# Two gated cross-attention and feed-forward layers over eight batch pairs

A Trainium2 kernel in raw Bass, and a series of changes to it. Each change is traced through the code, then its result is given.

The kernel pushes eight pairs of batch rows through a software pipeline: in step t part A attends for pair t, while B, Cc and D carry pairs t-1, t-2 and t-3 through the later layers. PE does the matmuls and transposes into the PSUM tensors `scores`, `bank_a`, `bank_b`, `gen`, `g6` and `g7`. ACT copies, makes the high parts of split operands and exponentiates; DVE takes maxima, sums, residuals and layer-norm applications; Pool adds pairs of probabilities and forms reciprocal standard deviations; SP loads and stores. All buffers are fixed and reused every step. Within the steps the engines are ordered by counting semaphores, most of whose thresholds are computed from t.

## The inputs

The reference program's inputs, by name, type and shape:

~~~text
x: float32 [16, 64, 512]
ctx_4096: float32 [16, 64, 512]
g_xattn: float32 [2]
g_ffn: float32 [2]
L0_xattn_Wq: float32 [64, 64]
L0_xattn_bq: float32 [64]
L0_xattn_Wk: float32 [64, 64]
L0_xattn_bk: float32 [64]
L0_xattn_Wv: float32 [64, 64]
L0_xattn_bv: float32 [64]
L0_ffn_gate: float32 [8, 16]
L0_ffn_kernel: float32 [512, 512]
L0_ffn_bias: float32 [512]
L0_ffn_lora_A: float32 [16, 32, 512]
L0_ffn_lora_B: float32 [16, 512, 32]
L0_ffn_lora_A_shared: float32 [32, 512]
L0_ffn_lora_B_shared: float32 [512, 32]
L1_xattn_Wq: float32 [64, 64]
L1_xattn_bq: float32 [64]
L1_xattn_Wk: float32 [64, 64]
L1_xattn_bk: float32 [64]
L1_xattn_Wv: float32 [64, 64]
L1_xattn_bv: float32 [64]
L1_xattn_Wo: float32 [64, 64]
L1_xattn_bo: float32 [64]
L1_ffn_quantized_weights: int8 [512, 512]
L1_ffn_scale_values: float32 [4096, 1]
L1_ffn_bias: float32 [512]
~~~

## The kernel

This version passes the check below. Parts that the changes do not touch are left out, as marked.

~~~python
from contextlib import ExitStack
import concourse.bass as bass
from concourse import mybir
F32 = mybir.dt.float32
F32R = mybir.dt.float32r
I8 = mybir.dt.int8
I32 = mybir.dt.int32
ALU = mybir.AluOpType
ACT = mybir.ActivationFunctionType
AX = mybir.AxisListType
P = 128
C = 64
T = 512
NB = 16
PAIRS = NB * C // P
KC = T // P
H = 8
E = T // H
NL, R = 16, 32
QB_ = 64
EPS = 1e-5
Q1 = C + 1
def flamingo_two_layers(nc, a, out):
    with ExitStack() as ctx:
        def sb(name, shape, dt=F32):
            return ctx.enter_context(nc.sbuf_tensor(name, shape, dt))
        def ps(name, shape):
            return ctx.enter_context(nc.psum_tensor(name, shape, F32))
        def sem(name):
            return ctx.enter_context(nc.semaphore(name))
# ... lines 31 to 180 left out
        qb_lo_done = sem("qb_lo_done")
        nat_ready = sem("nat_ready")
        max_done = sem("max_done")
        row_ready = sem("row_ready")
        row_done = sem("row_done")
        tr_ready = sem("tr_ready")
        exp_done = sem("exp_done")
        v0_ready = sem("v0_ready")
        v0_done = sem("v0_done")
        num_ready = sem("num_ready")
        numer_done = sem("numer_done")
        half_done = sem("half_done")
        last_half_done = sem("last_half_done")
        sum_done = sem("sum_done")
        den_ready = sem("den_ready")
        denom_done = sem("denom_done")
        recip_done = sem("recip_done")
        att_done = sem("att_done")
        x1_done = sem("x1_done")
        k1_ready = sem("k1_ready")
        k1_done = sem("k1_done")
        pn_done = sem("pn_done")
        v1_ready = sem("v1_ready")
        v1_done = sem("v1_done")
        xt_ready = sem("xt_ready")
# ... lines 206 to 237 left out
        def rows_of(dram, p):
            return dram[bass.ds(p * P, P), :]
        def whole(ap):
            return ap.rearrange("p a b -> p (a b)")
        def tail_ffn1(p):
            return (scores[1][:, 0, :], scores[0][:, 1, :], scores[0][:, 0, :])[p - PAIRS + 3]
        def ffn0_bank(A):
            return g7 if A else g6
        def low_rank_bank(A):
            return g6 if A else g7
        block = ctx.enter_context(nc.Block())
        def passed(eng):
            eng.sem_inc(waits_passed, 1)
# ... lines 251 to 261 left out
        def _(sp):
            def load_ctx2(p):
                for k in range(2):
                    sp.dma_start(ctx2[C * k:C * k + C],
                                 rows_of(c_rows, p).rearrange("(b c) t -> c b t", b=2)).then_inc(ctx2_in, 16)
            def store(p):
                sp.wait_ge(x4_done, p + 1)
                sp.dma_start(rows_of(o_rows, p), x4[:]).then_inc(stored, 16)
            def before():
# ... lines 271 to 275 left out
                for k in range(2):
                    half = slice(C * k, C * k + C)
                    sp.dma_start(diag[half, V0, half], a["L0_xattn_Wv"]).then_inc(w_v0, 16)
                    sp.dma_start(bv0_col[half, :], a["L0_xattn_bv"].unsqueeze(1)).then_inc(w_v0, 16)
                sp.dma_start(gate_t[:], a["L0_ffn_gate"].rearrange("b n -> n b"), allow_slow_non_contiguous=True).then_inc(w_lora_a, 16)
                sp.dma_start(lora_a[:], a["L0_ffn_lora_A"].rearrange("(c n) r i -> (n r) c i", n=4)).then_inc(w_lora_a, 16)
# ... lines 282 to 298 left out
                sp.dma_start(kern[:], a["L0_ffn_kernel"].rearrange("(k p) o -> p k o", p=P)).then_inc(w_kern, 16)
            def step(t, A, B, Cc, D, last=False):
                if A:
                    if B:
# ... lines 303 to 325 left out
        def _(act):
            def before():
                for k in range(2):
                    act.dma_start(wq_twice[:, k, :], a["L0_xattn_Wq"]).then_inc(w_m, 16)
                act.dma_start(wk_bk[:, 0:C], a["L0_xattn_Wk"]).then_inc(w_m, 16)
                act.dma_start(wk_bk[:, C:Q1], a["L0_xattn_bk"].unsqueeze(1)).then_inc(w_m, 16)
                act.dma_start(bq0[:], a["L0_xattn_bq"].unsqueeze(1)).then_inc(w_m, 16)
                split_ctx_b(0)
                split_ctx_a(0)
                act.wait_ge(w_gates, 16 * N_GATES)
                nc.scalar.activation(tg[:], gates[:], ACT.Tanh).then_inc(tg_done, 1)
            def effective_a(k):
                act.wait_ge(ae_ready, k + 1)
                nc.scalar.activation(ae_hi[:, :, k, :], gen[:, k % 2, 0:PAIRS * R].rearrange("p (b r) -> p b r", b=PAIRS),
                                     ACT.Copy).then_inc(ae_hi_done, 1)
            def shared_a():
                act.wait_ge(sh_ready, 1)
                nc.scalar.activation(low_a_hi[:, :, R:2 * R], g6[:, 0:P].rearrange("p (k r) -> p k r", k=KC),
                                     ACT.Copy).then_inc(ae_hi_done, 1)
            def turned_w1(k):
                act.wait_ge(w1_ready, k + 1)
                nc.scalar.activation(w1_hi[:, k, :], scores[1][:, k % 2, :], ACT.Copy).then_inc(w1_hi_done, 1)
            def effective_b(q):
                act.wait_ge(be_ready, 1)
                nc.scalar.activation(low_b[0:R].rearrange("r b (a m q) -> r (b a) m q", a=PAIRS, q=4)[:, :, :, q],
                                     gen[R * q:R * q + R].rearrange("r g (m x) -> r x (g m)", x=C),
                                     ACT.Copy).then_inc(be_done, 1)
            def take_denominator(t):
                act.wait_ge(den_ready, t + 1)
                nc.scalar.activation(denom[:], bank_b[:], ACT.Copy).then_inc(denom_done, 1)
            def split_ctx_b(p):
                act.wait_ge(ctx2_in, p * 32 + 32)
                if not (isinstance(p, int) and p == 0):
                    act.wait_ge(tr_ready, p * 4)
                nc.scalar.activation(cb[:], ctx2[:], ACT.Copy).then_inc(cb_hi_done, 1)
            def split_ctx_a(p):
                nc.scalar.activation(ca[0:C], ctx2[0:C], ACT.Copy).then_inc(ca_done, 1)
            def exponentials(t, b, g):
                act.wait_ge(tr_ready, t * 4 + (2 * b + g + 1))
                nc.scalar.activation(prob[:, b, 2 * g:2 * g + 2, :], scores[g][:], ACT.Exp).then_inc(exp_done, 1)
            def step(t, A, B, Cc, D, last=False):
                first = isinstance(t, int) and t == 0
                if A:
                    for b in range(2):
                        act.wait_ge(qk_ready, t * 2 + (b + 1))
                        if isinstance(t, int) and t == 0:
                            act.wait_ge(m_done, 2)
                        nc.scalar.activation(qa[:, b, :], (bank_a, bank_b)[b][0:Q1, :], ACT.Identity,
                                             bias=qk_bias[:]).then_inc(qa_done, 1)
                if D:
                    act.wait_ge(f1_ready, t - 2)
                    nc.scalar.activation(ffn1_gated[:], g7, ACT.Copy, scale=tg[:, GF1:GF1 + 1]).then_inc(gated_done, 1)
                if B:
                    act.wait_ge(xt_ready, t)
                    nc.scalar.activation(whole(xt_hi[:]), g6, ACT.Copy).then_inc(xt_hi_done, 1)
                if A:
                    for b in range(2):
                        act.wait_ge(qa_done, t * 2 + (b + 1))
                        nc.scalar.activation(qb[0:C, b, :], qa[0:C, b, :].bitcast(F32), ACT.Copy).then_inc(qb_hi_done, 1)
                if isinstance(t, int) and t == 1:
                    act.wait_ge(sh_done, 1)
                    nc.scalar.activation(low_b[R:2 * R, PAIRS // 2:],
                                         share_bt[R:2 * R, :].unsqueeze(1).broadcast_to([R, PAIRS // 2, T]),
                                         ACT.Copy).then_inc(low_b_done, 1)
                if B:
                    act.wait_ge(low_ready, t)
                    nc.scalar.activation(low[0:C, :], low_rank_bank(A)[0:C, 0:P], ACT.Copy).then_inc(low_done, 1)
                if first:
                    effective_a(0)
                if A:
                    exponentials(t, 0, 0)
                    act.wait_ge(v0_ready, t + 1)
                    nc.scalar.activation(whole(v0[:]), bank_a[:], ACT.Copy).then_inc(v0_done, 1)
                if first:
                    effective_a(1)
                if A:
                    exponentials(t, 0, 1)
                if Cc:
                    act.wait_ge(yt_ready, t - 1)
                    nc.scalar.activation(whole(yt_hi[:]), g7, ACT.Copy).then_inc(yt_hi_done, 1)
                if A:
                    exponentials(t, 1, 0)
                    exponentials(t, 1, 1)
                if first:
                    effective_a(2)
                    act.wait_ge(w_kern, 16)
                    nc.scalar.activation(kern_hi[:], kern[:], ACT.Copy).then_inc(kern_hi_done, 1)
                    turned_w1(0)
                    turned_w1(1)
# ... lines 415 to 429 left out
                if B:
                    act.wait_ge(pt_ready, t)
                    pt = gen[0:E].rearrange("e g (h d) -> e (g h) d", d=P)
                    for b in range(2):
                        nc.scalar.activation(prob1t[C * b:C * b + C], pt[:, :, C * b:C * b + C],
                                             ACT.Copy).then_inc(pt_done, 1)
                if A:
                    act.wait_ge(num_ready, t + 1)
                    nc.scalar.activation(numer[:], bank_a[:], ACT.Copy).then_inc(numer_done, 1)
                if B:
                    act.wait_ge(o1_ready, t)
                    nc.scalar.activation(heads[:], g6, ACT.Copy).then_inc(heads_done, 1)
                if A:
                    if first:
                        act.wait_ge(w_attn1, 16 * N_ATTN1)
                    act.wait_ge(v1_ready, t + 1)
                    nc.scalar.activation(v1[:], scores[0][:, 1, :], ACT.Identity, bias=bv1_col[:]).then_inc(v1_done, 1)
                if first:
                    effective_b(2)
# ... lines 449 to 451 left out
        def _(pe):
            mm = nc.tensor.matmul
            def before():
                pe.wait_ge(w_m, 16 * N_M)
                mm(bank_a[:, 0:Q1], whole(wq_twice[:]), wk_bk[:], start=True, stop=True).then_inc(m_ready, 1)
                mm(bank_b[0:Q1, 0:1], wk_bk[:], bq0[:], start=True, stop=True).then_inc(m_ready, 1)
            def gate_and_wv0():
# ... lines 459 to 467 left out
            def turn_diag():
                pe.wait_ge(w_attn1, 16 * N_ATTN1)
                for n in (WQ, WK, WV, WO):
                    last = nc.tensor.transpose(g7[:, (n - 1) * P:n * P], diag[:, n, :], ident[:])
                last.then_inc(diag_ready, 1)
            def effective_a(k):
                if k == 0:
                    pe.wait_ge(mix_done, 2)
                    pe.wait_ge(diag_done, 1)
                elif k == 1:
                    pe.wait_ge(diag_done, 5)
                else:
                    pe.wait_ge(ae_lo_done, k - 1)
                for c in range(KC):
                    last = mm(gen[:, k % 2, 0:PAIRS * R], lora_a[:, c, k * P:k * P + P],
                              mix_a[:, c * PAIRS:(c + 1) * PAIRS, :].rearrange("p b r -> p (b r)"),
                              start=(c == 0), stop=(c == KC - 1))
                last.then_inc(ae_ready, 1)
            def shared():
                pe.wait_ge(ae_lo_done, 3)
                for k in range(KC):
                    last = nc.tensor.transpose(g6[:, k * R:k * R + R], share_a[:, k * P:k * P + P], ident[0:R, 0:R])
                last.then_inc(sh_ready, 1)
                pe.wait_ge(w_lora_b, 16 * N_LORA_B)
                pe.wait_ge(ae_lo_done, 4)
                for k in range(KC):
                    last = nc.tensor.transpose(g7[0:R, k * P:k * P + P], share_b[:, k, :], ident[:])
                last.then_inc(sh_ready, 1)
            def turn_w1(k):
                pe.wait_ge(w1_deq_done, KC)
                if k < 2:
                    pe.wait_ge(exp_done, 4)
                else:
                    pe.wait_ge(w1_lo_done, k - 1)
                for o in range(KC):
                    last = nc.tensor.transpose(scores[1][:, k % 2, o * P:o * P + P], w1_deq[:, o, k * P:k * P + P], ident[:])
                last.then_inc(w1_ready, 1)
# ... lines 505 to 512 left out
            def make_qk(t):
                pe.wait_ge(cb_lo_done, t + 1)
                pe.wait_ge(ca_done, t + 1)
                if isinstance(t, int) and t == 0:
                    pe.wait_ge(m_done, 3)
                else:
                    pe.wait_ge(numer_done, t)
                    pe.wait_ge(denom_done, t)
                for b in range(2):
                    to = (bank_a, bank_b)[b][0:Q1, :]
                    mm(to, m_hi[:], cb[:, b, :], start=True, stop=False)
                    mm(to, m_lo[:], ca[0:C, b, :], start=False, stop=True).then_inc(qk_ready, 1)
            def natural(t, b, g):
                pe.wait_ge(qa_done, t * 2 + (b + 1))
                if b == 0 and not (isinstance(t, int) and t == 0):
                    if g == 0:
                        pe.wait_ge(k1_done, t)
                        pe.wait_ge(v1_done, t)
                    else:
                        pe.wait_ge(exp_done, t * 4)
                        if isinstance(t, int) and t == 1:
                            pe.wait_ge(w1_lo_done, KC)
                elif b == 1:
                    pe.wait_ge(max_done, t * 4 + (g + 1))
                for j in range(2):
                    c = 2 * g + j
                    last = mm(scores[g][:, j, :], qa[:, b, c * P:c * P + P], ca[:, b, :], start=True, stop=True)
                last.then_inc(nat_ready, 1)
            def max_rows(t, b):
                pe.wait_ge(max_done, t * 4 + (2 * b + 2))
                if b == 0:
                    pe.wait_ge(qb_lo_done, t * 2 + 2)
                else:
                    pe.wait_ge(row_done, t * 2 + 1)
                for c in range(KC):
                    last = nc.tensor.transpose(bank_b[0:1, c * P:c * P + P], neg_max[:, b, c:c + 1], ident[:])
                last.then_inc(row_ready, 1)
            def transposed(t, b, g):
                pe.wait_ge(row_done, t * 2 + (b + 1))
                pe.wait_ge(qb_lo_done, t * 2 + (b + 1))
                pe.wait_ge(qb_hi_done, t * 2 + (b + 1))
                if b == 0:
                    pe.wait_ge(max_done, t * 4 + (g + 3))
                else:
                    pe.wait_ge(exp_done, t * 4 + (g + 1))
                for j in range(2):
                    c = 2 * g + j
                    mm(scores[g][:, j, :], ca[:, b, c * P:c * P + P], qa[:, b, :], start=True, stop=False)
                    last = mm(scores[g][:, j, :], cb[:, b, c * P:c * P + P], qb[:, b, :], start=False, stop=True)
                last.then_inc(tr_ready, 1)
            def make_v0(t):
# ... lines 564 to 568 left out
                last.then_inc(v0_ready, 1)
            def numerator(t, chunks):
                pe.wait_ge(v0_done, t + 1)
                for c in chunks:
                    if c % 2 == 0:
                        pe.wait_ge(exp_done, t * 4 + (3 + c // 2))
                    for b in range(2):
                        last = mm(bank_a[C * b:C * b + C, :], v0[:, c, C * b:C * b + C], prob[:, b, c, :],
                                  start=(c == 0), stop=(c == KC - 1))
                return last
            def denominator(t):
                pe.wait_ge(sum_done, t * 2 + 2)
                pe.wait_ge(row_done, t * 2 + 2)
                for b in range(2):
                    last = mm(bank_b[C * b:C * b + C, :], ones[:], prob_sum[:, b, :], start=True, stop=True)
                last.then_inc(den_ready, 1)
            def make_k1(t):
                pe.wait_ge(ctx1_in, t * 16 + 16)
                pe.wait_ge(exp_done, t * 4 + 3)
                for c in range(KC):
                    last = mm(scores[0][:, 0, c * P:c * P + P], ctx1[:, c * P:c * P + P], diag_t[:, WK, :], start=True, stop=True)
                last.then_inc(k1_ready, 1)
            def make_v1(t):
                mm(scores[0][:, 1, :], diag_t[:, WV, :], ctx1[:], start=True, stop=True).then_inc(v1_ready, 1)
            def turn_x(t, Cc):
                pe.wait_ge(ln_done[1], t)
                if isinstance(t, int) and t == 1:
                    pe.wait_ge(be_done, 4)
                if Cc:
                    pe.wait_ge(heads_done, t - 1)
                for c in range(KC):
                    last = nc.tensor.transpose(g6[:, c * P:c * P + P], norm[1][:, c * P:c * P + P], ident[:])
                last.then_inc(xt_ready, 1)
            def low_rank(t, bank):
                pe.wait_ge(low_a_done, t * 2)
                pe.wait_ge(xt_lo_done, t)
                for c in range(KC):
                    for n, (w, x) in enumerate(((low_a_hi, xt_hi), (low_a_lo, xt_hi), (low_a_hi, xt_lo))):
                        last = mm(bank[0:Q1 + 1, 0:P], w[:, c, :], x[:, c, :], start=(c == 0 and n == 0),
                                  stop=(c == KC - 1 and n == 2))
                last.then_inc(low_ready, 1)
            def ffn0_hi(t, bank):
                pe.wait_ge(xt_hi_done, t)
                if isinstance(t, int) and t == 1:
                    pe.wait_ge(kern_lo_done, 1)
# ... lines 614 to 624 left out
            def make_q1(t):
# ... lines 626 to 628 left out
                last.then_inc(q1_ready, 1)
            def head_scores(t, Cc):
                pe.wait_ge(q1_done, t)
                if Cc:
                    pe.wait_ge(yt_lo_done, t - 1)
                passed(pe)
                for h in range(H):
                    rows = slice(E * (h % 2), E * (h % 2) + E)
                    for b in range(2):
                        cols = slice(C * b, C * b + C)
                        last = mm(gen[cols, h % 2, (h // 2) * E:(h // 2) * E + E], q1t[rows, h // 2, cols],
                                  k1t[rows, h // 2, cols], start=True, stop=True)
                last.then_inc(s1_ready, 1)
# ... lines 642 to 657 left out
            def project(t, bank):
                pe.wait_ge(heads_done, t - 1)
                mm(bank, diag_t[:, WO, :], heads[:], start=True, stop=True).then_inc(wo_ready, 1)
            def turn_y(t, A, B):
# ... lines 662 to 666 left out
                last.then_inc(yt_ready, 1)
            def ffn1(p, bank, chunks):
                pe.wait_ge(yt_lo_done, p + 1)
                for c in chunks:
                    for n, (x, w) in enumerate(((yt_hi, w1_hi), (yt_hi, w1_lo), (yt_lo, w1_hi))):
                        last = mm(bank, x[:, c, :], w[:, c, :], start=(c == 0 and n == 0), stop=(c == KC - 1 and n == 2))
                return last
            def step(t, A, B, Cc, D, last=False):
                first = isinstance(t, int) and t == 0
                if A:
                    make_qk(t)
                if D:
                    ffn1(t - 3, g7, range(KC)).then_inc(f1_ready, 1)
                if B and not A:
                    pe.wait_ge(exp_done, 4 * PAIRS)
                    ffn1(PAIRS - 3, tail_ffn1(PAIRS - 3), [0, 1])
                if B:
                    turn_x(t, Cc)
                if Cc and not A:
                    project(t, scores[1][:, 1, :])
                if A:
                    natural(t, 0, 0)
                if A:
                    natural(t, 0, 1)
                if first:
                    gate_and_wv0()
                if B and not A:
                    ffn1(PAIRS - 3, tail_ffn1(PAIRS - 3), [2])
                if A and B:
                    if D:
                        pe.wait_ge(gated_done, t - 2)
                    ffn0_hi(t, ffn0_bank(A))
                if A:
                    natural(t, 1, 0)
                if B:
                    low_rank(t, low_rank_bank(A))
                if A:
                    max_rows(t, 0)
                    natural(t, 1, 1)
                if Cc and A:
                    pe.wait_ge(low_done, t)
                    project(t, g6)
                if first:
                    effective_a(0)
                    turn_diag()
                if B and not A:
                    ffn0_hi(t, ffn0_bank(A))
                if B:
                    ffn0_lo(t, ffn0_bank(A))
                if B and not A:
                    ffn1(PAIRS - 3, tail_ffn1(PAIRS - 3), [3]).then_inc(f1_ready, 1)
                if A:
                    transposed(t, 0, 0)
                    max_rows(t, 1)
                    make_v0(t)
                if first:
                    effective_a(1)
                if A:
                    transposed(t, 0, 1)
                if Cc and not B:
                    ffn1(PAIRS - 2, tail_ffn1(PAIRS - 2), [3]).then_inc(f1_ready, 1)
                if A:
                    transposed(t, 1, 0)
                if Cc:
                    turn_y(t, A, B)
                if B and not A:
                    pe.wait_ge(v1_done, PAIRS)
                    ffn1(PAIRS - 2, tail_ffn1(PAIRS - 2), [0])
                if B:
                    make_q1(t)
                if A:
                    transposed(t, 1, 1)
                if first:
                    effective_a(2)
                if A:
                    make_k1(t)
                if B:
                    head_scores(t, Cc)
                if B and not A:
                    ffn1(PAIRS - 2, tail_ffn1(PAIRS - 2), [1, 2])
                if A:
                    numerator(t, [0, 1])
                if first:
                    turn_w1(0)
                    turn_w1(1)
                    effective_a(3)
                if A:
                    denominator(t)
                    numerator(t, [2])
                if first:
                    shared()
                    turn_w1(2)
                    turn_w1(3)
                if B:
                    turn_probs(t)
                if A:
                    numerator(t, [3]).then_inc(num_ready, 1)
                if A:
                    make_v1(t)
                if first:
                    effective_b()
                if B:
                    head_values(t)
                if Cc and not B:
                    ffn1(PAIRS - 1, tail_ffn1(PAIRS - 1), range(KC)).then_inc(f1_ready, 1)
            run(pe, before, step)
        @block.vector
        def _(dve):
            v = nc.vector
            def ln_stats(i, src, count):
                v.bn_stats(stats[i][:], src[:]).then_inc(bn_done[i], 1)
                ln_mean_var(i, count)
            def ln_mean_var(i, count):
                dve.wait_ge(bn_done[i], count)
                passed(dve)
                v.bn_aggr(mean_var[i][:], stats[i][:]).then_inc(mv_done[i], 1)
            def ln_apply(i, src, count):
                dve.wait_ge(rstd_done[i], count)
                v.tensor_scalar(norm[i][:], src[:], mean_var[i][:, 0:1], rstd[i][:], ALU.subtract,
                                ALU.mult).then_inc(ln_done[i], 1)
            def add_last_pair(t):
                dve.wait_ge(exp_done, t * 4 + 4)
                dve.wait_ge(sum_done, t * 2 + 1)
                v.tensor_tensor(half[:, 1, :], prob[:, 1, 2, :], prob[:, 1, 3, :], ALU.add).then_inc(last_half_done, 1)
            def add_pairs(t, b):
                if b == 0:
                    dve.wait_ge(half_done, t * 3 + 2)
                else:
                    dve.wait_ge(half_done, t * 3 + 3)
                    dve.wait_ge(last_half_done, t + 1)
                v.tensor_tensor(prob_sum[:, b, :], half[:, 0, :], half[:, 1, :], ALU.add).then_inc(sum_done, 1)
            def before():
                v.memset(diag[0:C, :, C:P], 0.0)
                v.memset(diag[C:P, :, 0:C], 0.0)
                v.memset(ca[C:Q1].bitcast(F32), 1.0)
                v.memset(low[C:Q1, :], 1.0).then_inc(dve_const, 1)
                dve.wait_ge(pool_const, 2)
                v.tensor_reduce(eq_r[:], ident[:].rearrange("p (q r) -> p r q", q=4), AX.X, ALU.add).then_inc(gate_done, 1)
                v.tensor_reduce(eq_o[:], ident[:].rearrange("p (n o) -> p o n", n=NL), AX.X, ALU.add).then_inc(gate_done, 1)
                dve.wait_ge(m_ready, 1)
                v.tensor_copy(m_hi[:], bank_a[:, 0:Q1]).then_inc(m_hi_done, 1)
                dve.wait_ge(m_ready, 2)
                v.tensor_copy(qk_bias[:], bank_b[0:Q1, 0:1]).then_inc(m_done, 1)
                dve.wait_ge(m_hi_done, 1)
                v.tensor_tensor(m_lo[:], bank_a[0:C, 0:Q1], m_hi[0:C, :].bitcast(F32), ALU.subtract).then_inc(m_done, 2)
                dve.wait_ge(cb_hi_done, 1)
                v.tensor_tensor(cb[0:C], ctx2[0:C], cb[0:C].bitcast(F32), ALU.subtract).then_inc(cb_lo_done, 1)
                dve.wait_ge(x_ln_in, 16)
                ln_stats(0, x_ln, 1)
                ln_apply(0, x_ln, 1)
            def gate_and_wv0():
                dve.wait_ge(tg_done, 1)
                dve.wait_ge(gate_ready, 1)
                v.tensor_scalar(diag_t[:, V0, :], g6[:, P:2 * P], tg[:, GX0:GX0 + 1], None, ALU.mult).then_inc(diag_done, 1)
                v.tensor_scalar(bv0_col[:], bv0_col[:], tg[:, GX0:GX0 + 1], None, ALU.mult).then_inc(row_bias_done, 1)
                v.tensor_copy(gate_p[:], g6[:, 0:5 * PAIRS]).then_inc(gate_done, 1)
                dve.wait_ge(gate_done, 3)
                v.tensor_tensor(mix_a[:], gate_p[:, 0:KC * PAIRS].unsqueeze(2).broadcast_to([P, KC * PAIRS, R]),
# ... lines 825 to 827 left out
            def turned_diag():
                dve.wait_ge(diag_ready, 1)
                for n in (WQ, WK, WV):
                    v.tensor_copy(diag_t[:, n, :], g7[:, (n - 1) * P:n * P]).then_inc(diag_done, 1)
                v.tensor_scalar(diag_t[:, WO, :], g7[:, (WO - 1) * P:WO * P], tg[:, GX1:GX1 + 1], None,
                                ALU.mult).then_inc(diag_done, 1)
                v.tensor_scalar(bo_col[:], bo_col[:], tg[:, GX1:GX1 + 1], None, ALU.mult).then_inc(row_bias_done, 1)
            def effective_a(k):
                dve.wait_ge(ae_hi_done, k + 1)
                v.tensor_tensor(ae_lo[:, :, k, :], gen[:, k % 2, 0:PAIRS * R].rearrange("p (b r) -> p b r", b=PAIRS),
                                ae_hi[:, :, k, :].bitcast(F32), ALU.subtract).then_inc(ae_lo_done, 1)
            def shared():
                dve.wait_ge(ae_hi_done, KC + 1)
                v.tensor_tensor(low_a_lo[:, :, R:2 * R], g6[:, 0:P].rearrange("p (k r) -> p k r", k=KC),
                                low_a_hi[:, :, R:2 * R].bitcast(F32), ALU.subtract).then_inc(ae_lo_done, 1)
                dve.wait_ge(sh_ready, 2)
                v.tensor_copy(share_bt[R:2 * R, :], g7[0:R, :]).then_inc(sh_done, 1)
            def spread_shared_b():
                dve.wait_ge(sh_done, 1)
                v.tensor_copy(low_b[R:2 * R, 0:PAIRS // 2],
                              share_bt[R:2 * R, :].unsqueeze(1).broadcast_to([R, PAIRS // 2, T])).then_inc(low_b_done, 1)
# ... lines 849 to 859 left out
            def effective_b(q):
                dve.wait_ge(be_ready, 1)
                v.tensor_copy(low_b[0:R].rearrange("r b (a m q) -> r (b a) m q", a=PAIRS, q=4)[:, :, :, q],
                              gen[R * q:R * q + R].rearrange("r g (m x) -> r x (g m)", x=C)).then_inc(be_done, 1)
            def output_projected(t, bank, again):
                dve.wait_ge(wo_ready, t - 1)
                if again:
                    dve.wait_ge(x3b_done, t - 2)
                v.scalar_tensor_tensor(out=x3[:], in0=bank, scalar=bo_col[:], in1=x2[:], op0=ALU.add,
                                       op1=ALU.add).then_inc(x3_done, 1)
            def turned_y(t):
                dve.wait_ge(yt_hi_done, t - 1)
                v.tensor_tensor(whole(yt_lo[:]), g7, whole(yt_hi[:]).bitcast(F32), ALU.subtract).then_inc(yt_lo_done, 1)
            def finish(p):
                dve.wait_ge(x3b_done, p + 1)
                dve.wait_ge(stored, 16 * (p + 1))
                dve.wait_ge(f1_ready, p + 1)
                v.scalar_tensor_tensor(out=x4[:], in0=tail_ffn1(p), scalar=tg[:, GF1:GF1 + 1], in1=x3b[:],
                                       op0=ALU.mult, op1=ALU.add).then_inc(x4_done, 1)
            def maximum(t, b, g):
                dve.wait_ge(nat_ready, t * 4 + (2 * b + g + 1))
                v.tensor_reduce(neg_max[:, b, 2 * g:2 * g + 2], scores[g][:], AX.X, ALU.max,
                                negate=True).then_inc(max_done, 1)
            def invert_denominator(t):
                dve.wait_ge(denom_done, t + 1)
                v.reciprocal(recip[:], denom[:]).then_inc(recip_done, 1)
            def shift_row(t, b):
                dve.wait_ge(row_ready, t * 2 + (b + 1))
                v.tensor_tensor(qa[C:Q1, b, :], bank_b[0:1, :], qa[C:Q1, b, :].bitcast(F32), ALU.add).then_inc(row_done, 1)
            def step(t, A, B, Cc, D, last=False):
                first = isinstance(t, int) and t == 0
                if A:
                    for b in range(2):
                        dve.wait_ge(qa_done, t * 2 + (b + 1))
                        v.scalar_tensor_tensor(out=qb[C:P, b, :], in0=(bank_a, bank_b)[b][0:C, :], scalar=qk_bias[0:C, :],
                                               in1=qa[0:C, b, :].bitcast(F32), op0=ALU.add, op1=ALU.subtract).then_inc(qb_lo_done, 1)
                if B:
                    dve.wait_ge(xt_hi_done, t)
                    v.tensor_tensor(whole(xt_lo[:]), g6, whole(xt_hi[:]).bitcast(F32), ALU.subtract).then_inc(xt_lo_done, 1)
                if A:
                    maximum(t, 0, 0)
                    maximum(t, 0, 1)
                if first:
                    gate_and_wv0()
                if A:
                    maximum(t, 1, 0)
                    shift_row(t, 0)
                if A:
                    maximum(t, 1, 1)
                if Cc:
                    output_projected(t, g6 if A else scores[1][:, 1, :], D or not A)
                if isinstance(t, int) and t == 1:
                    spread_shared_b()
                if first:
                    effective_a(0)
                    turned_diag()
                if Cc:
                    dve.wait_ge(x3_done, t - 1)
                    ln_stats(3, x3, t - 1)
                if B and not A:
                    ln_apply(3, x3, t - 1)
                if B:
                    dve.wait_ge(f0_ready, t)
                    v.scalar_tensor_tensor(out=x2[:], in0=ffn0_bank(A), scalar=tg[:, GF0:GF0 + 1], in1=x1[:], op0=ALU.mult,
                                           op1=ALU.add).then_inc(x2_done, 1)
                    dve.wait_ge(x2_done, t)
                    v.bn_stats(stats[2][:], x2[:]).then_inc(bn_done[2], 1)
                    if A:
                        shift_row(t, 1)
                    ln_mean_var(2, t)
                if Cc and not B:
                    finish(PAIRS - 2)
                if A and not B:
                    shift_row(t, 1)
                if Cc and (A or not B):
                    ln_apply(3, x3, t - 1)
                if first:
                    dequantise_w1()
# ... lines 938 to 946 left out
                    turned_y(t)
                if B:
                    dve.wait_ge(q1_ready, t)
                    v.tensor_tensor(q1t[:], g6.rearrange("p (k m) -> p k m", k=KC),
                                    whole(bq1_row[:]).unsqueeze(1).broadcast_to([P, KC, P]), ALU.add).then_inc(q1_done, 1)
                if B and not A:
                    finish(PAIRS - 3)
                if A:
                    add_pairs(t, 0)
                if A and not last:
                    dve.wait_ge(v0_ready, t + 1)
                    ln_apply(0, x_ln, t + 2)
                if A:
                    add_last_pair(t)
                if B:
                    dve.wait_ge(s1_ready, t)
                    s1 = gen[:, :, 0:H // 2 * E].rearrange("p g (h e) -> p g h e", e=E)
                    v.tensor_reduce(head_max[:].rearrange("p (g h) -> p g h", g=2), s1, AX.X, ALU.max).then_inc(hmax_done, 1)
                    dve.wait_ge(hmax_done, t)
                    v.tensor_tensor(shifted[:].rearrange("p (g h) e -> p g h e", g=2), s1,
                                    head_max[:].rearrange("p (g h) -> p g h", g=2).unsqueeze(3).broadcast_to([P, 2, H // 2, E]),
                                    ALU.subtract).then_inc(shift_done, 1)
                if A:
                    add_pairs(t, 1)
                if first:
                    effective_a(2)
# ... lines 973 to 979 left out
                if B:
                    dve.wait_ge(p1_done, t)
                    v.tensor_reduce(head_sum[:], prob1[:], AX.X, ALU.add).then_inc(hsum_done, 1)
                    dve.wait_ge(hsum_done, t)
                    v.reciprocal(head_rec[:], head_sum[:]).then_inc(hrec_done, 1)
# ... lines 985 to 989 left out
                if A:
# ... lines 991 to 999 left out
                    v.scalar_tensor_tensor(out=x1[:], in0=att[:], scalar=bv0_col[:], in1=x_res[:],
                                           op0=ALU.add, op1=ALU.add).then_inc(x1_done, 1)
                    dve.wait_ge(x1_done, t + 1)
                    ln_stats(1, x1, t + 1)
                    if first:
                        effective_b(0)
                        effective_b(1)
                    dve.wait_ge(k1_ready, t + 1)
                    v.tensor_tensor(k1t[:], scores[0][:, 0, :].rearrange("p (k m) -> p k m", k=KC),
                                    whole(bk1_row[:]).unsqueeze(1).broadcast_to([P, KC, P]), ALU.add).then_inc(k1_done, 1)
                    ln_apply(1, x1, t + 1)
            run(dve, before, step)
        @block.gpsimd
        def _(pool):
            g = nc.gpsimd
            def ln_rstd(i, count):
                pool.wait_ge(mv_done[i], count)
                passed(pool)
                g.tensor_scalar(var_eps[i][:], mean_var[i][:, 1:2], EPS, 1.0, ALU.add, ALU.mult).then_inc(eps_done[i], 1)
                pool.wait_ge(eps_done[i], count)
                g.tensor_tensor(rstd[i][:], var_eps[i][:], neg_half[:], ALU.pow).then_inc(rstd_done[i], 1)
            def add_pair(t, b, k):
                if k == 0 and not (b == 0 and isinstance(t, int) and t == 0):
                    pool.wait_ge(sum_done, t * 2 + b)
                pool.wait_ge(exp_done, t * 4 + (2 * b + k + 1))
                g.tensor_tensor(half[:, k, :], prob[:, b, 2 * k, :], prob[:, b, 2 * k + 1, :], ALU.add).then_inc(half_done, 1)
            def split_ctx_low(p):
                pool.wait_ge(cb_hi_done, p + 1)
                g.tensor_tensor(cb[0:C], ctx2[0:C], cb[0:C].bitcast(F32), ALU.subtract).then_inc(cb_lo_done, 1)
            def before():
                g.memset(neg_half[:], -0.5)
                g.memset(ones[:], 1.0)
                g.memset(low_a_hi[:, :, 2 * R:].bitcast(F32), 0.0)
                g.memset(low_a_lo[:, :, 2 * R:].bitcast(F32), 0.0)
                g.memset(sel_a[:], 0.0).then_inc(pool_zero, 1)
                g.memset(sel_b[:], 0.0).then_inc(pool_zero, 1)
                g.memset(ident[:], 0.0).then_inc(pool_zero, 1)
                pool.wait_ge(pool_zero, 3)
                g.affine_select(out=ident[:], in_=ident[:], compare_op=ALU.not_equal, fill=1.0, base=0,
                                pattern=[[-1, P]], channel_multiplier=1).then_inc(pool_const, 1)
                g.affine_select(out=sel_a[:], in_=sel_a[:], compare_op=ALU.not_equal, fill=1.0, base=0,
                                pattern=[[-4, KC], [-1, 4], [0, R]], channel_multiplier=1)
                g.affine_select(out=sel_b[:], in_=sel_b[:], compare_op=ALU.not_equal, fill=1.0, base=0,
                                pattern=[[-1, NL], [0, PAIRS]], channel_multiplier=1).then_inc(pool_const, 1)
                ln_rstd(0, 1)
            def step(t, A, B, Cc, D, last=False):
# ... lines 1046 to 1056 left out
                if D:
                    pool.wait_ge(x3b_done, t - 2)
                    pool.wait_ge(gated_done, t - 2)
                    pool.wait_ge(stored, t * 16 - 32)
                    g.tensor_tensor(x4[:], ffn1_gated[:], x3b[:], ALU.add).then_inc(x4_done, 1)
                if Cc:
                    ln_rstd(3, t - 1)
                if B:
                    ln_rstd(2, t)
                if A:
                    add_pair(t, 0, 0)
                    add_pair(t, 0, 1)
                if A and not last:
                    ln_rstd(0, t + 2)
                if A:
                    add_pair(t, 1, 0)
                if A and not last:
                    split_ctx_low(t + 1)
                if Cc:
                    if isinstance(t, int) and t == 2:
                        pool.wait_ge(b1_done, 1)
                    if not A:
                        pool.wait_ge(x4_done, t - 2)
                    g.tensor_tensor(x3b[:], x3[:], b1_row[:], ALU.add).then_inc(x3b_done, 1)
                if first:
                    pool.wait_ge(kern_hi_done, 1)
                    g.tensor_tensor(kern_lo[:], kern[:], kern_hi[:].bitcast(F32), ALU.subtract).then_inc(kern_lo_done, 1)
                if A:
                    ln_rstd(1, t + 1)
            run(pool, before, step)
_INS = ["x", "ctx_4096", "g_xattn", "g_ffn", "L0_xattn_Wq", "L0_xattn_bq", "L0_xattn_Wk", "L0_xattn_bk",
# ... lines 1088 to 1091 left out
def kernel(**inputs):
# ... lines 1093 to 1098 left out
    for name in _INS:
# ... lines 1100 to 1103 left out
        args[name] = nc.dram_tensor(f"in_{name}", arr.shape, _mybir.dt.from_np(arr.dtype), kind="ExternalInput").ap()
    out = nc.dram_tensor("out_x", (NB, C, T), _mybir.dt.float32, kind="ExternalOutput").ap()
# ... lines 1106 to 1109 left out
~~~

## The check

Each version is built for the chip and then run in the instruction-level simulator with its race detector on. The run must end, and the outputs must be finite and agree with the reference within bounds. A version can fail by a data race (a PSUM bank conflict among them), a semaphore race, a deadlock, NaN or inf, wrong values, a read of memory that it has not written, or a refusal by the build. The simulator fills memory that was never written with NaN and refuses most reads of bytes that still belong to an earlier tile.

## Change 1, to the kernel above

~~~diff
--- before.py
+++ after.py
@@ -786,7 +786,6 @@
                                 ALU.mult).then_inc(ln_done[i], 1)
             def add_last_pair(t):
                 dve.wait_ge(exp_done, t * 4 + 4)
-                dve.wait_ge(sum_done, t * 2 + 1)
                 v.tensor_tensor(half[:, 1, :], prob[:, 1, 2, :], prob[:, 1, 3, :], ALU.add).then_inc(last_half_done, 1)
             def add_pairs(t, b):
                 if b == 0:
~~~

The change removes the `sum_done` wait from `add_last_pair`, leaving `exp_done` as that function's only wait. Two things are to be checked: whether the write of `half[:, 1, :]` is still ordered behind the read of it by `add_pairs(t, 0)`, and whether that write is ordered behind Pool's own write of `half[:, 1, :]` in `add_pair(t, 0, 1)`.

On DVE, `add_pairs(t, 0)` reads both slices of `half` and raises `sum_done` to 2t+1; `ln_apply(0, x_ln, t + 2)` follows, then `add_last_pair(t)` writes `half[:, 1, :]`. At t = 0 the waits in between are `v0_ready` >= 1, `rstd_done[0]` >= 2 and `exp_done` >= 4. Pool raises `rstd_done[0]` in `ln_rstd(0, t + 2)`, ahead of its own `sum_done` wait in `add_pair(t, 1, 0)`. PE issues `make_v0(t)` and `transposed(t, 1, 1)` ahead of its `sum_done` wait in `denominator(t)`. None of the three counts therefore shows that the read has completed, and issue order on DVE is not completion: the Trainium skill, "VectorE: DVE Perf Modes", says the drain between ops is no data-visibility fence.

Pool makes three adds per trip, and `add_pair(t, 0, 1)` raises `half_done` to 3t+2. `add_pairs(t, 0)` waits for that count before `add_last_pair(t)` is issued, so the two writes are ordered. The write of `half[:, 1, :]` against the read by `add_pairs(0, 0)` is not, and that is a data race in the first step.

Verdict: it fails with a data race.

Result: the version failed with a data race.

~~~text
RaceCondition: Single-core race (core 0)
WRITE(half) without proper synchronization with prior op READ(half) which is DVE instruction #41, but this WRITE is only synchronized with DVE instructions through #40.
Prior Instruction I-1746 : DVE TensorTensor wait:S[half_done]>=2 out=[dt.float32@prob_sum_set:[[1024, 128], [1, 512]]] in=[dt.float32@half_set:[[1024, 128], [1, 512]], dt.float32@half_set+512:[[1024, 128], [1, 512]]] op=AluOpType.add  update:S[sum_done]++1
Current Instruction I-1751 : DVE TensorTensor wait:S[exp_done]>=4 out=[dt.float32@half_set+512:[[1024, 128], [1, 512]]] in=[dt.float32@prob_set+3072:[[4096, 128], [1, 512]], dt.float32@prob_set+3584:[[4096, 128], [1, 512]]] op=AluOpType.add  update:S[last_half_done]++1
~~~

## Change 2, to the kernel above

~~~diff
--- before.py
+++ after.py
@@ -372,12 +372,12 @@
                             act.wait_ge(m_done, 2)
                         nc.scalar.activation(qa[:, b, :], (bank_a, bank_b)[b][0:Q1, :], ACT.Identity,
                                              bias=qk_bias[:]).then_inc(qa_done, 1)
+                if B:
+                    act.wait_ge(xt_ready, t)
+                    nc.scalar.activation(whole(xt_hi[:]), g6, ACT.Copy).then_inc(xt_hi_done, 1)
                 if D:
                     act.wait_ge(f1_ready, t - 2)
                     nc.scalar.activation(ffn1_gated[:], g7, ACT.Copy, scale=tg[:, GF1:GF1 + 1]).then_inc(gated_done, 1)
-                if B:
-                    act.wait_ge(xt_ready, t)
-                    nc.scalar.activation(whole(xt_hi[:]), g6, ACT.Copy).then_inc(xt_hi_done, 1)
                 if A:
                     for b in range(2):
                         act.wait_ge(qa_done, t * 2 + (b + 1))
@@ -582,12 +582,12 @@
                 for b in range(2):
                     last = mm(bank_b[C * b:C * b + C, :], ones[:], prob_sum[:, b, :], start=True, stop=True)
                 last.then_inc(den_ready, 1)
-            def make_k1(t):
+            def make_k1(t, chunks):
                 pe.wait_ge(ctx1_in, t * 16 + 16)
                 pe.wait_ge(exp_done, t * 4 + 3)
-                for c in range(KC):
+                for c in chunks:
                     last = mm(scores[0][:, 0, c * P:c * P + P], ctx1[:, c * P:c * P + P], diag_t[:, WK, :], start=True, stop=True)
-                last.then_inc(k1_ready, 1)
+                return last
             def make_v1(t):
                 mm(scores[0][:, 1, :], diag_t[:, WV, :], ctx1[:], start=True, stop=True).then_inc(v1_ready, 1)
             def turn_x(t, Cc):
@@ -676,12 +676,14 @@
                 if A:
                     make_qk(t)
                 if D:
-                    ffn1(t - 3, g7, range(KC)).then_inc(f1_ready, 1)
+                    ffn1(t - 3, g7, [0, 1, 2])
                 if B and not A:
                     pe.wait_ge(exp_done, 4 * PAIRS)
                     ffn1(PAIRS - 3, tail_ffn1(PAIRS - 3), [0, 1])
                 if B:
                     turn_x(t, Cc)
+                if D:
+                    ffn1(t - 3, g7, [3]).then_inc(f1_ready, 1)
                 if Cc and not A:
                     project(t, scores[1][:, 1, :])
                 if A:
@@ -723,8 +725,6 @@
                     effective_a(1)
                 if A:
                     transposed(t, 0, 1)
-                if Cc and not B:
-                    ffn1(PAIRS - 2, tail_ffn1(PAIRS - 2), [3]).then_inc(f1_ready, 1)
                 if A:
                     transposed(t, 1, 0)
                 if Cc:
@@ -738,20 +738,20 @@
                     transposed(t, 1, 1)
                 if first:
                     effective_a(2)
-                if A:
-                    make_k1(t)
                 if B:
                     head_scores(t, Cc)
                 if B and not A:
-                    ffn1(PAIRS - 2, tail_ffn1(PAIRS - 2), [1, 2])
+                    ffn1(PAIRS - 2, tail_ffn1(PAIRS - 2), [1, 2, 3]).then_inc(f1_ready, 1)
                 if A:
                     numerator(t, [0, 1])
+                    make_k1(t, [0, 1])
                 if first:
                     turn_w1(0)
                     turn_w1(1)
                     effective_a(3)
                 if A:
                     denominator(t)
+                    make_k1(t, [2, 3]).then_inc(k1_ready, 1)
                     numerator(t, [2])
                 if first:
                     shared()
@@ -915,13 +915,17 @@
                     turned_diag()
                 if Cc:
                     dve.wait_ge(x3_done, t - 1)
-                    ln_stats(3, x3, t - 1)
+                    v.bn_stats(stats[3][:], x3[:]).then_inc(bn_done[3], 1)
+                if Cc and not (A and B):
+                    ln_mean_var(3, t - 1)
                 if B and not A:
                     ln_apply(3, x3, t - 1)
                 if B:
                     dve.wait_ge(f0_ready, t)
                     v.scalar_tensor_tensor(out=x2[:], in0=ffn0_bank(A), scalar=tg[:, GF0:GF0 + 1], in1=x1[:], op0=ALU.mult,
                                            op1=ALU.add).then_inc(x2_done, 1)
+                    if Cc and A:
+                        ln_mean_var(3, t - 1)
                     dve.wait_ge(x2_done, t)
                     v.bn_stats(stats[2][:], x2[:]).then_inc(bn_done[2], 1)
                     if A:
~~~

The change splits `ffn1` around `turn_x`, splits and delays `make_k1`, regroups a tail `ffn1`, swaps two ACT copies and defers some `ln_mean_var(3, ...)` calls. Two things are to be checked: whether `g7` holds its partial sum until chunk 3 raises `f1_ready`, and whether Pool's `ln_rstd(3, t - 1)` gets `mv_done[3]` without any engine waiting on work queued behind it.

`ffn1` starts its group at `c == 0 and n == 0` and stops it at `c == KC - 1 and n == 2`. Between chunks `[0, 1, 2]` and chunk 3, `turn_x(t, Cc)` writes 512 fp32 columns of `g6`, a full 2 KiB bank; the Trainium skill, "PSUM — Partial Sum Buffer", confines what a starting matmul clears to its own bank. `ffn0_hi` takes `g7` after `gated_done` >= t-2, so the partial sum stands. ACT now takes `xt_ready` before `f1_ready`, which is PE's order.

With A, B and Cc, DVE's `ln_mean_var(3, t - 1)` now follows the `f0_ready` wait. Pool's call after `ln_rstd(3, t - 1)` is `ln_rstd(2, t)`, whose `mv_done[2]` already stood behind that wait. `rstd_done[3]` comes later too, but its consumer `ln_apply(3, x3, t - 1)` stands after `ln_mean_var(2, t)` on DVE, so no circle arises.

`k1_ready` now follows `denominator(t)`, whose `sum_done` >= 2t+2 DVE raises before waiting for `k1_ready`. Tail chunks `[1, 2, 3]` close the group that `[0]` opened in the same step.

Verdict: it passes the check.

Result: the version passed the check.

## Change 3, on top of change 2

~~~diff
--- before.py
+++ after.py
@@ -725,6 +725,8 @@
                     effective_a(1)
                 if A:
                     transposed(t, 0, 1)
+                if Cc and not B:
+                    ffn1(PAIRS - 2, tail_ffn1(PAIRS - 2), [3]).then_inc(f1_ready, 1)
                 if A:
                     transposed(t, 1, 0)
                 if Cc:
@@ -741,7 +743,7 @@
                 if B:
                     head_scores(t, Cc)
                 if B and not A:
-                    ffn1(PAIRS - 2, tail_ffn1(PAIRS - 2), [1, 2, 3]).then_inc(f1_ready, 1)
+                    ffn1(PAIRS - 2, tail_ffn1(PAIRS - 2), [1, 2])
                 if A:
                     numerator(t, [0, 1])
                     make_k1(t, [0, 1])
~~~

Chunk 3 of `ffn1(PAIRS - 2, ...)`, with its `f1_ready` increment, moves from the step without A to the next step, the one without B. Two things are to be checked: whether `scores[0][:, 1, :]`, `yt_hi` and `yt_lo` stay untouched until chunk 3 has run, and whether `f1_ready` reaches `finish(PAIRS - 2)` without PE first needing `ln_done[3]` from that step.

`PAIRS` is 16*64/128 = 8, so the chunks belong to pair 6: `[0]` opens the group in `scores[0][:, 1, :]`, `[1, 2]` continue it, and `[3]` stops it one step later. Between `[1, 2]` and `[3]` PE calls `turn_probs(t)` and `head_values(t)`, whose results ACT reads from `gen` and `g6`, and `project(t, scores[1][:, 1, :])`. The open bank is none of these targets. ACT rewrites `yt_hi` behind `yt_ready` >= 8, and DVE rewrites `yt_lo` behind `yt_hi_done`. That `yt_ready` comes from `turn_y`, issued after chunk 3, and the Trainium skill, "TensorE: Matmul & The Clock Gate", has matmuls complete in program order. Both operands are therefore read first.

In the last step, t = 9, DVE's `finish(PAIRS - 2)` waits for `f1_ready` >= 7 ahead of `ln_apply(3, x3, t - 1)`. PE passes `heads_done` >= 8 and `yt_lo_done` >= 7, both from step 8, runs `project` and chunk 3, and raises `f1_ready` to 7 before it enters `turn_y`. Nothing on that path needs `ln_done[3]` of step 9.

Verdict: it passes the check.

Result: the version passed the check.

## Change 4, to the kernel above

~~~diff
--- before.py
+++ after.py
@@ -702,10 +702,11 @@
                     low_rank(t, low_rank_bank(A))
                 if A:
                     max_rows(t, 0)
-                    natural(t, 1, 1)
                 if Cc and A:
                     pe.wait_ge(low_done, t)
                     project(t, g6)
+                if A:
+                    natural(t, 1, 1)
                 if first:
                     effective_a(0)
                     turn_diag()
~~~

On PE, `project(t, g6)` and its `low_done` wait move ahead of `natural(t, 1, 1)`, while the DVE order stays as it was. Two things are to be checked: whether the waits of `project` can be met before `maximum(t, 1, 1)` has run on DVE, and whether every earlier reader of `g6` has finished when `project` overwrites it.

`project(t, g6)` now sits behind `low_done` >= t and `heads_done` >= t-1. ACT raises `low_done` before `exponentials(t, 0, 0)`, from the `low_rank` result that PE issued before `max_rows(t, 0)`; `low_rank` needs `low_a_done` >= 2t, a wait that already stood ahead of `natural(t, 1, 1)`, and `xt_lo_done` >= t, which DVE raises ahead of `maximum(t, 0, 0)`. `heads_done` comes from ACT's step t-1. Neither count passes through `maximum(t, 1, 1)`. `natural(t, 1, 1)` then waits for `max_done` >= 4t+2, supplied by `maximum(t, 0, 1)`. DVE takes `nat_ready` 4t+4 and next `wo_ready` t-1, neither of which PE holds back for a later DVE count, so no circle closes.

In step t with A, B and Cc, `g6` first holds the output of `turn_x`, read by ACT into `xt_hi` and by DVE into `xt_lo`. DVE's read waits for `xt_hi_done`, and `low_rank` waits for `xt_lo_done` before it overwrites the bank. ACT then copies `g6[0:C, 0:P]` into `low`, and `project` waits for that `low_done`. The DVE readers of step t-1 precede `ln_apply(1, x1, t)`, whose `ln_done[1]` `turn_x` awaited. `natural(t, 1, 1)` writes only `scores[1]`, so the swap leaves the order of writers of `g6` unchanged.

Verdict: it passes the check.

Result: the version passed the check.
